# A change to a kernel

A Trainium2 kernel in raw Bass. Each change is traced through the code before it is run; then its result is given, and at the end why.

## The inputs

From the reference program:

~~~python
kernel_name = 'mk_seq_postln_d1_jaxref_r4_a4c088'
~~~

The reference program's inputs, by name, type and shape:

~~~text
L0_attn_hidden_states: float32 [2, 2048, 256]
L0_attn_w_qkv: float32 [1024, 256]
L0_attn_w_gated: float32 [512, 256]
L0_attn_w_proj: float32 [256, 512]
L0_attn_decay: float32 [8]
L0_ffn_w_gate: float32 [704, 256]
L0_ffn_w_up: float32 [704, 256]
L0_ffn_w_down: float32 [256, 704]
~~~

## The kernel

This version passes the check below. Parts that the changes do not touch are left out, as marked.

~~~python
from contextlib import ExitStack
import numpy as np
import concourse.bass as bass
from concourse import mybir
from concourse.alu_op_type import AluOpType as ALU
F32 = mybir.dt.float32
BF16 = mybir.dt.bfloat16
F32R = mybir.dt.float32r
U32 = mybir.dt.uint32
I32 = mybir.dt.int32
ACT = mybir.ActivationFunctionType
AX = mybir.AxisListType
P = 128
BATCH, SEQ, DM = 2, 2048, 256
QK, VD, HEADS = 256, 512, 8
DQ, DV = QK // HEADS, VD // HEADS
FF = 704
BLOCK = 16
KC = DM // P
CHUNKS = SEQ // P
TILES = BATCH * CHUNKS
PAIRS = QK // 2
GROUPS = 2
PER = HEADS // GROUPS
WIN = 2 * QK + 2 * VD
BANK = 512
GU = 2 * FF
GU_TILES = GU // P
VC = VD // P
# ... lines 30 to 42 left out
ROOT_K = 0.703952253 / ROOT_A
ROOT_C = 0.703952253 * 2.38924456 / ROOT_A
ROOT_1 = -(10.0 / 3.0) / ROOT_A ** 2
ROOT_2 = 5.0 / ROOT_A ** 4
POW_STEPS = 2 + P.bit_length() - 1
POW_PITCH = 264
LOOP_FROM, LOOP_TO = 3, TILES // 2 - 1
PIECES = LOOP_TO - LOOP_FROM
W4 = GU_TILES * DM + KC * FF
PIECE = W4 // PIECES
assert PIECE * PIECES == W4 and PIECE % BLOCK == 0
NORMS = HEADS + 1
ZEROED = 4
LAG = 3
NORM_STEPS = 8
# ... lines 58 to 63 stand in the diff
            return ctx.enter_context(nc.sbuf_tensor(name, shape, dt))
        def psum(name, shape):
            return ctx.enter_context(nc.psum_tensor(name, shape, F32))
        def sem(name):
            return ctx.enter_context(nc.semaphore(name))
        turn = psum("turn", [P, BANK])
# ... lines 70 to 79 stand in the diff
        w4 = sb("w4", [P, W4])
        wgu_hi = sb("wgu_hi", [P, KC, GU], F32R)
        wgu_lo = sb("wgu_lo", [P, KC, GU], F32R)
        powers = sb("powers", [HEADS, POW_PITCH])
        dcol = sb("dcol", [HEADS, 1])
        dq = sb("dq", [P, GROUPS, P])
        shared = sb("shared", [P, 7 * HEADS * P])
        def views(buffer, *shapes):
            parts, at = [], 0
            for shape in shapes:
                size = int(np.prod(shape))
                axes = "abc"[:len(shape)]
                dims = dict(zip(axes, shape))
                flat = buffer[:, at:at + size]
                parts.append(flat if len(shape) == 1 else flat.rearrange(f"p ({' '.join(axes)}) -> p {' '.join(axes)}", **dims))
# ... lines 95 to 101 stand in the diff
        xt = sb("xt", [P, 2, DM])
        tab = sb("tab", [P, 2, 2, PAIRS])
        qk_cos = sb("qk_cos", [P, 2, 2, PAIRS])
        qkT = sb("qkT", [P, 2 * GROUPS, P])
        qdT = sb("qdT", [P, GROUPS, P])
        kd = sb("kd", [P, QK])
        state = sb("state", [P, 2, GROUPS, DV])
        v_mean = sb("v_mean", [P, KC * HEADS])
        stats = sb("stats", [P, 6])
        moments = sb("moments", [P, 2, 1 + NORMS])
        var, root, rsq, fine, poly, rstd = (sb(k, [P, 2, NORMS]) for k in ("var", "root", "rsq", "fine", "poly", "rstd"))
        shift = sb("shift", [P, 2, 1])
        squares = sb("squares", [P, VD])
        opened = sb("opened", [P, 2, VD])
        gatedT_hi = sb("gatedT_hi", [P, VC * P], F32R)
        gatedT_lo = sb("gatedT_lo", [P, VC * P], F32R)
        wproj_hi = sb("wproj_hi", [P, VC, DM], F32R)
        wproj_lo = sb("wproj_lo", [P, VC, DM], F32R)
        resid = sb("resid", [P, 2, DM])
        x1 = sb("x1", [P, TILES, DM])
        def quantiser(name, cols, bufs, **given):
            return {"amax": sb(name + "_amax", [P, cols // BLOCK]), "inv": sb(name + "_inv", [P, cols // BLOCK]),
                    "scale": sb(name + "_scale", [P, bufs, cols // BLOCK]),
# ... lines 125 to 128 left out
        x_fp4 = quantiser("x", 2 * DM, 1)
        x_steps = sb("x_steps", [P, TILES, DM], BF16)
        x_scales = sb("x_scales", [P, TILES, DM // BLOCK])
        to_state = 2 * (2 * QK + 3 * VD)
        silu, h, hq, resid2, y_out, _, h_unit, h_packed = views(
            shared, (FF,), (FF,), (2, FF), (2, DM), (2, DM), (to_state - 4 * FF - 4 * DM,), (2, FF), (2, FF))
        h_steps, h_size = (h_packed[:, k].bitcast(BF16).rearrange("p (b k) -> p b k", k=FF) for k in range(2))
        (hT_hi, wdown_hi), (hT_lo, wdown_lo) = (
            views(w[:].rearrange("p c n -> p (c n)"), (2, FC * P), (FC, DM)) for w in (win_hi, win_lo))
        h_fp4 = quantiser("h", FF, 2, unit=h_unit, rounder=h_size)
        h_shifted = sem("h_shifted")
        xq = sb("xq", [P, 2, DM])
# ... lines 141 to 145 left out
        ld_const, ld_proj, ld_w4, ld_decay = (sem(s) for s in ("ld_const", "ld_proj", "ld_w4", "ld_decay"))
        ld_win = [sem(f"ld_win{j}") for j in range(WIN // BANK)]
# ... lines 148 to 159 left out
        cos_done, sin_done, rot_ready = sem("cos_done"), sem("sin_done"), sem("rot_ready")
# ... lines 161 to 163 left out
        out_done, upd_done = sem("out_done"), sem("upd_done")
        state_summed, state_placed = sem("state_summed"), sem("state_placed")
        squared, opened_ready, heads_summed, resid_stats_done, resid_summed = (
            sem(s) for s in ("squared", "opened_ready", "heads_summed", "resid_stats_done", "resid_summed"))
# ... lines 168 to 171 left out
        resid_done, x1_ready = sem("resid_done"), sem("x1_ready")
# ... lines 173 to 175 left out
        silu_done = [sem("silu0_done"), sem("silu1_done")]
        h_done = [sem("h0_done"), sem("h1_done")]
        hT_done, hT_hi_ready, hT_lo_ready, z_done = sem("hT_done"), sem("hT_hi_ready"), sem("hT_lo_ready"), sem("z_done")
        resid2_done, stats2_done, pair_step = sem("resid2_done"), sem("stats2_done"), sem("pair_step")
        pair_ready, out_ready, xq_ready = sem("pair_ready"), sem("out_ready"), sem("xq_ready")
        xt_dram = x_tok.rearrange("b (c p) k -> c b p k", p=P)
        xf_dram = x_feat.rearrange("b (k p) (c t) -> c b p k t", p=P, t=P)
        tab_dram = tables.rearrange("(c p) f w j -> c p f w j", p=P)
        out_dram = out.rearrange("b (c p) k -> c b p k", p=P)
        w4_gu = w4[:, 0:GU_TILES * DM].rearrange("p (r k) -> p r k", k=DM)
        w4_down = w4[:, GU_TILES * DM:W4].rearrange("p (r k) -> p r k", k=FF)
        raw, wproj = views(x1[:].rearrange("p t k -> p (t k)"), (KC, WIN), (VC, DM))
        GU_COLS = [(BANK * j, min(BANK, GU - BANK * j)) for j in range(3)]
        G1 = FF - BANK
        U1 = BANK - G1
# ... lines 191 to 196 stand in the diff
        spread = lambda t: t.unsqueeze(2).to_broadcast([P, t.shape[1], BLOCK])
        def need(eng, s, value):
            if not (isinstance(value, int) and value <= 0):
                eng.wait_ge(s, value)
        def both_loops(eng, body, ffn_body, finish):
            first, last = 2 * LOOP_FROM, 2 * LOOP_TO
            for n in range(-2, first):
                body(n, n % 2, None)
            with eng.Fori(LOOP_FROM, LOOP_TO) as i:
                for b in range(2):
                    body(2 * i + b, b, i - LOOP_FROM)
            for n in range(last, TILES):
                body(n, n % 2, None)
            ffn_body(-2, 0)
            ffn_body(-1, 1)
            for n in range(first):
                finish(n)
                ffn_body(n, n % 2)
            finish(first)
            with eng.Fori(LOOP_FROM, LOOP_TO) as i:
                for b in range(2):
                    ffn_body(2 * i + b, b)
            for n in range(last, TILES + 5):
                ffn_body(n, n % 2)
        def valid(n):
            return not isinstance(n, int) or 0 <= n < TILES
        def in_turn(n):
            return valid(n) and valid(n + LAG)
        def weights(n, part):
            return W_PARTS[part] if isinstance(n, int) and n == TILES - 1 else ()
# ... lines 227 to 233 stand in the diff
            return [t for t in (n - 5, n - 4) if valid(t)]
        def columns(t, n):
            if not isinstance(n, int):
                return t[:, bass.ds((n - 5) * (t.shape[1] // TILES), 2 * (t.shape[1] // TILES))]
            tiles = tiles_of(n)
            return t[:, tiles[0] * (t.shape[1] // TILES):(tiles[-1] + 1) * (t.shape[1] // TILES)]
        def width(n):
            return DM * len(tiles_of(n))
        def loads(n, b):
            return 16 * ((n - b) // 2 + 1) if isinstance(n, int) else 8 * (n - b) + 16
        block = ctx.enter_context(nc.Block())
        @block.sync
        def _(sp):
            def load_xf(c, b):
                n = 2 * c + b
                need(sp, x_hi_ready, n - 1)
                need(sp, x_lo_ready, n - 1)
                sp.dma_start(xf[:, b], xf_dram[c, b]).then_inc(ld_xf[b], 16)
            def load_xt(c, b):
                need(sp, resid_done, 2 * c + b - 1)
                sp.dma_start(xt[:, b], xt_dram[c, b]).then_inc(ld_xt[b], 16)
            def load_tab(c):
                need(sp, cos_done, 2 * c)
                need(sp, sin_done, 2 * c)
                sp.dma_start(tab[:], tab_dram[c]).then_inc(ld_tab, 16)
            load_xf(0, 0)
            sp.dma_start(dcol[:], decay.rearrange("(h a) -> h a", a=1)).then_inc(ld_decay, 16)
            load_xf(0, 1)
            load_tab(0)
            sp.dma_start(ident[:], eye).then_inc(ld_const, 16)
            sp.wait_ge(pow_step, POW_STEPS)
            sp.dma_start(pow_dram, powers[:].unsqueeze(1).to_broadcast([HEADS, P, POW_PITCH])).then_inc(pow_saved, 16)
            load_xf(1, 0)
            load_xf(1, 1)
            sp.wait_ge(pow_saved, 16)
            for g in range(GROUPS):
                src = bass.AP(tensor=pow_dram.tensor, offset=g * PER * P * POW_PITCH + P,
                             ap=[[POW_PITCH - 1, P], [P * POW_PITCH, PER], [1, P]])
                sp.dma_start(dmask[:].rearrange("p (j g) t -> p j g t", g=GROUPS)[:, :, g, :], src).then_inc(ld_mask, 16)
            for j in range(PER):
                src = bass.AP(tensor=pow_dram.tensor, offset=j * P * POW_PITCH + P + 1,
                             ap=[[0, DQ], [PER * P * POW_PITCH, GROUPS], [1, P]])
                sp.dma_start(dq[DQ * j:DQ * (j + 1)], src).then_inc(ld_mask, 16)
            sp.dma_start(wproj[:], w_proj.rearrange("(c p) n -> p c n", p=P)).then_inc(ld_proj, 16)
            sp.dma_start(w4_gu, w_gu.rearrange("(r p) k -> p r k", p=P)).then_inc(ld_w4, 16)
            sp.dma_start(w4_down, w_down.rearrange("(r p) k -> p r k", p=P)).then_inc(ld_w4, 16)
            load_tab(1)
            def load_chunk(c):
                load_xf(c + 1, 0)
                load_xf(c + 1, 1)
                load_tab(c + 1)
                for b in range(2):
                    load_xt(c - 1, b)
            load_chunk(1)
            with sp.Fori(2, CHUNKS - 1) as c:
                load_chunk(c)
            for c in (CHUNKS - 2, CHUNKS - 1):
                for b in range(2):
                    load_xt(c, b)
            def store(c, b):
                sp.wait_ge(out_ready, 2 * c + b + 1)
                sp.dma_start(out_dram[c, b], y_out[:, b]).then_inc(stored[b], 16)
            with sp.Fori(0, CHUNKS) as c:
                for b in range(2):
                    store(c, b)
            for b in range(2):
                sp.wait_ge(stored[b], 16 * CHUNKS)
        @block.scalar
        def _(act):
            for j in range(WIN // BANK):
                cols = slice(BANK * j, BANK * (j + 1))
                act.dma_start(raw[:, :, cols], w_in.rearrange("(c p) n -> p c n", p=P)[:, :, cols]).then_inc(ld_win[j], 16)
            def split_x(n, b):
                act.wait_ge(ld_xf[b], loads(n, b))
                need(act, g_done, n - 1)
                act.activation(x_hi[:, b], xf[:, b], ACT.Copy).then_inc(x_hi_ready, 1)
            def copy_gatedT(n):
                act.wait_ge(gated_turned, n + 1)
                need(act, y_done, n)
                act.activation(gatedT_hi[:], turn[:], ACT.Copy).then_inc(gatedT_ready, 1)
            def round_x_from(n):
                act.wait_ge(x_fp4["step"], FP4_STEPS // 2 * (n - 2))
                part = x_fp4["rounder"][:, 0, 0:width(n)]
                act.activation(part, part, ACT.Copy, bias=ROUNDER_FROM, scale=ROUNDER_BY).then_inc(x_fp4["rounder_ready"], 2)
            def round_w_from(piece):
                act.wait_ge(w_fp4["step"], FP4_STEPS * (piece + 1))
                part = w_fp4["rounder"][:, 0]
                act.activation(part, part, ACT.Copy, bias=ROUNDER_FROM, scale=ROUNDER_BY).then_inc(w_fp4["rounder_ready"], 1)
            def size_h(n, b):
                act.wait_ge(h_fp4["step"], H_STEPS * (n + 1))
                act.activation(h_size[:, b], h_unit[:, b], ACT.Abs, scale=SIZE_BY).then_inc(h_fp4["rounder_ready"], 1)
            def copy_qkT(n):
                act.wait_ge(turned, n + 1)
                need(act, scores_done, n)
                need(act, qd_ready, n)
                act.activation(qkT[:].rearrange("p c t -> p (c t)"), turn[:], ACT.Copy).then_inc(qkT_ready, 1)
            def copy_v(n, b):
                act.wait_ge(v_done, n + 1)
                need(act, out_done, n - 1)
                act.activation(vs[:, b], proj[:, 1], ACT.Copy).then_inc(v_copied, 1)
            def open_gate(n, b):
                act.wait_ge(g_done, n + 1)
                need(act, opened_ready, n - 1)
                act.activation(gate[:, b], proj[:, 2], ACT.Silu).then_inc(gate_ready, 1)
# ... lines 338 to 344 stand in the diff
                need(act, gated_turned, n - 1)
                for k in range(HEADS):
                    cols = slice(DV * k, DV * (k + 1))
                    last = act.activation(gated[:, b, cols], opened[:, b, cols], ACT.Copy, scale=rstd[:, b, 1 + k:2 + k])
                last.then_inc(gated_ready, 1)
            def norm_x1(n):
                act.wait_ge(joint_ready, n)
                for row, t in enumerate((n - 5, n - 4)):
                    if valid(t):
                        act.activation(x1[:, t], resid[:, 1 - row], ACT.Identity, bias=shift[:, row], scale=rstd[:, row, 0:1]).then_inc(x1_ready, 1)
            def place_state(n, b):
                act.wait_ge(state_summed, n + 1)
# ... lines 357 to 363 stand in the diff
                    copy_qkT(n)
                if valid(n):
                    open_gate(n, b)
                if valid(n + 2) and not (isinstance(n, int) and n < 0):
                    split_x(n + 2, b)
                if piece is not None and b == 1:
                    round_w_from(piece)
                if in_turn(n - LAG):
                    copy_gatedT(n - LAG)
                for group in weights(n, 0):
                    turn_weights(group)
                if carried(n - 1):
                    place_state(n - 1, 1 - b)
                if valid(n - 2):
                    normalise_heads(n - 2, b)
                if b == 1 and tiles_of(n - 1):
                    round_x_from(n - 1)
                if valid(n + 1):
                    copy_v(n + 1, 1 - b)
                if isinstance(n, int) and n == 0:
                    act.wait_ge(ld_proj, 16)
                    act.activation(wproj_hi[:], wproj, ACT.Copy).then_inc(wproj_hi_ready, 1)
                if valid(n):
                    square_heads(n)
                for group in weights(n, 1):
                    turn_weights(group)
                if b == 0 and tiles_of(n):
                    norm_x1(n)
                for group in weights(n, 2):
                    turn_weights(group)
            split_x(0, 0)
            for j in range(WIN // BANK):
                cols = slice(BANK * j, BANK * (j + 1))
                act.wait_ge(ld_win[j], 16)
                if j == 1:
                    act.wait_ge(v_centred, 1)
                act.activation(win_hi[:, :, cols], raw[:, :, cols], ACT.Copy).then_inc(win_hi_ready, 1)
            split_x(1, 1)
            def turn_weights(group):
                act.wait_ge(w_turned, group + 1)
                if group < len(GU_GROUPS):
                    c, r, m = GU_GROUPS[group]
                    act.activation(wgu_hi[:, c, P * r:P * (r + m)], proj[:, group % 3, 0:P * m], ACT.Copy).then_inc(w_hi_ready, 1)
                    return
                c = 2 * (group - len(GU_GROUPS))
                src = proj[:, group % 3]
                old = DM if c + 2 == FC else BANK
                act.activation(wdown_hi[:, c:c + 2].rearrange("p c n -> p (c n)")[:, 0:old], src[:, 0:old], ACT.Copy).then_inc(w_hi_ready, 1)
                if old < BANK:
                    act.activation(wdown_hi[F_OLD:P, c + 1], src[F_OLD:P, old:BANK], ACT.Copy).then_inc(w_hi_ready, 1)
            def split_xq(n, b):
# ... lines 415 to 417 left out
                act.activation(xq_hi[:, b].rearrange("p c t -> p (c t)"), turn[:, 0:DM], ACT.Copy).then_inc(xq_hi_ready, 1)
            def open_ffn(n, part):
                act.wait_ge(gu_done[part], n + 1)
                need(act, h_done[1], n)
                cols = (0, BANK) if part == 0 else (BANK, FF)
                act.activation(silu[:, cols[0]:cols[1]], proj[:, part, 0:cols[1] - cols[0]], ACT.Silu).then_inc(silu_done[part], 1)
            def split_h(n, b):
                act.wait_ge(hT_done, n + 1)
                need(act, z_done, n - 1)
                act.activation(hT_hi[:, b, 0:BANK], score[:, 0], ACT.Copy)
                act.activation(hT_hi[:, b, BANK:], score[:, 1, 0:FC * P - BANK], ACT.Copy).then_inc(hT_hi_ready, 1)
            def norm_out(n, b):
                act.wait_ge(pair_ready, n + 2 - b)
                need(act, stored[b], loads(n, b) - 16)
                act.activation(y_out[:, b], resid2_of(n, b), ACT.Identity, bias=pair["shift"][:, b:b + 1], scale=pair["rstd"][:, b:b + 1]).then_inc(out_ready, 1)
# ... lines 433 to 446 left out
            def finish(n):
                if n < LAG:
                    copy_gatedT(TILES - LAG + n)
# ... lines 450 to 462 left out
        @block.vector
        def _(dve):
            dve.memset(powers[:], 0.0).then_inc(zeroed, 1)
            dve.memset(state[:], 0.0).then_inc(zeroed, 1)
            dve.memset(state_bd[:], 0.0).then_inc(zeroed, 1)
            dve.memset(moments[:], 1.0).then_inc(zeroed, 1)
            dve.memset(w_fp4["scale"][:], 0.0).then_inc(w_fp4["ready"], 1)
            dve.wait_ge(zeroed, ZEROED)
            dve.memset(powers[:, P:P + 1], 1.0).then_inc(pow_step, 1)
            dve.wait_ge(ld_decay, 16)
            dve.tensor_copy(powers[:, P + 1:P + 2], dcol[:]).then_inc(pow_step, 1)
            m, steps = 1, 2
            while m < P:
                dve.wait_ge(pow_step, steps)
# ... lines 477 to 490 stand in the diff
                need(dve, turned, n - 1)
                need(dve, kd_ready, n - 1)
                half = rot[:, b].rearrange("p (w h o e) -> p w h o e", w=2, h=HEADS, o=2)
                qk_sin = proj[:, 0].rearrange("p (w o j) -> p w o j", w=2, o=2)
                part = lambda t, o: t[:, :, o].rearrange("p w (h e) -> p w h e", h=HEADS)
                dve.tensor_tensor(half[:, :, :, 0], part(qk_cos, 0), part(qk_sin, 1), ALU.subtract)
                dve.tensor_tensor(half[:, :, :, 1], part(qk_cos, 1), part(qk_sin, 0), ALU.add).then_inc(rot_ready, 1)
            def decay_q(n):
                dve.wait_ge(qkT_ready, n + 1)
                if isinstance(n, int) and n == 0:
                    dve.wait_ge(ld_mask, 16 * (GROUPS + PER))
                need(dve, out_done, n)
                dve.tensor_tensor(qdT[:].rearrange("p g t -> p (g t)"), turn[:, 0:GROUPS * P],
                                  dq[:].rearrange("p g t -> p (g t)"), ALU.mult).then_inc(qd_ready, 1)
            def decay_scores(n):
                dve.wait_ge(scores_done, n + 1)
                if isinstance(n, int) and n == 0:
                    dve.wait_ge(ld_mask, 16 * (GROUPS + PER))
                need(dve, out_done, n)
                dve.tensor_tensor(ret[:].rearrange("p (j g) t -> p j (g t)", g=GROUPS), row_scores,
                                  dmask[:].rearrange("p (j g) t -> p j (g t)", g=GROUPS), ALU.mult).then_inc(ret_ready, 1)
            def add_resid(n, b):
                dve.wait_ge(y_done, n + 1)
                dve.wait_ge(ld_xt[b], loads(n, b))
                need(dve, x1_ready, n - 1)
                dve.tensor_tensor(resid[:, b], y, xt[:, b], ALU.add).then_inc(resid_done, 1)
            def resid_stats(n, b):
                dve.wait_ge(resid_done, n + 1)
                dve.bn_stats(stats[:], resid[:, b]).then_inc(resid_stats_done, 1)
            def apply_gate(n, b):
# ... lines 521 to 527 stand in the diff
                dve.wait_ge(squared, n + 1)
                dve.tensor_reduce(moments[:, b, 2:2 + HEADS], head_cols(squares[:]), AX.X, ALU.add).then_inc(heads_summed, 1)
            def resid_moments(n, b):
                dve.bn_aggr(moments[:, b, 0:2], stats[:]).then_inc(resid_summed, 1)
            def last_moments(n, b):
                dve.wait_ge(resid_stats_done, n + 1)
                resid_moments(n, 1 - b)
            def sum_state(n, b):
                dve.wait_ge(upd_done, n + 1)
                need(dve, state_placed, n - 1)
                need(dve, state_summed, n)
                for g in range(GROUPS):
                    last = dve.scalar_tensor_tensor(state[:, b, g], state[:, b, g], dq[:, g, P - 1:P], upd[:, g], ALU.mult, ALU.add)
                last.then_inc(state_summed, 1)
            def joint_done(n):
# ... lines 543 to 545 left out
            def joint_var(n):
                if valid(n - 2):
                    dve.wait_ge(heads_summed, n)
                need(dve, resid_summed, n - 3 if not isinstance(n, int) else min(n - 3, TILES))
# ... lines 550 to 577 left out
            def joint_root(n):
                dve.wait_ge(joint_step, joint_done(n) + 8)
                need(dve, gated_ready, n - 2 if not isinstance(n, int) else min(n - 2, TILES))
# ... lines 581 to 586 left out
            def x_max(n):
                dve.wait_ge(x1_ready, n - 3 if not isinstance(n, int) else min(n - 3, TILES))
                at = slice(0, width(n) // BLOCK)
                dve.tensor_reduce(x_fp4["amax"][:, at], over_blocks(columns(x1_flat, n)), AX.X, ALU.max, apply_absolute_value=True).then_inc(
# ... lines 591 to 593 left out
            def x_scale(n):
                at = slice(0, width(n) // BLOCK)
                dve.wait_ge(x_fp4["step"], x_done(n) + 1)
                dve.tensor_scalar(columns(scales_flat, n), x_fp4["amax"][:, at], 1.0 / FP4_MAX, SCALE_MIN, ALU.mult, ALU.max)
                dve.tensor_scalar(x_fp4["inv"][:, at], x_fp4["amax"][:, at], TIE_DOWN / FP4_MAX, SCALE_MIN * TIE_DOWN,
                                  ALU.mult, ALU.max).then_inc(x_fp4["step"], 1)
            def x_inverse(n):
                at = slice(0, width(n) // BLOCK)
                dve.wait_ge(x_fp4["step"], x_done(n) + 2)
                dve.reciprocal(x_fp4["inv"][:, at], x_fp4["inv"][:, at]).then_inc(x_fp4["step"], 1)
# ... lines 604 to 616 left out
            def w_scale(piece):
                dve.wait_ge(w_fp4["ready"], piece + 1)
                dve.wait_ge(w_fp4["step"], FP4_STEPS * piece + 1)
                dve.tensor_scalar(w_fp4["scale"][:, 0], w_fp4["amax"][:], 1.0 / FP4_MAX, SCALE_MIN, ALU.mult, ALU.max)
# ... lines 621 to 634 left out
            def h_scale(n, b):
                need(dve, h_fp4["ready"], n - 1)
                dve.wait_ge(h_fp4["step"], H_STEPS * n + 1)
                dve.tensor_scalar(h_fp4["scale"][:, b], h_fp4["amax"][:], 1.0 / FP4_MAX, SCALE_MIN, ALU.mult, ALU.max)
# ... lines 639 to 650 left out
            def body(n, b, piece):
# ... lines 652 to 672 left out
                    w_exponent(piece)
                if valid(n):
                    decay_scores(n)
                if in_turn(n - LAG):
                    split_gated(n - LAG)
                for group in weights(n, 0):
                    turn_weights(group)
                if carried(n):
                    sum_state(n, b)
                if joint:
                    joint_fine_product(n)
                    joint_poly(n)
                    joint_root(n)
                    joint_shift(n)
                if x:
# ... lines 688 to 699 stand in the diff
                    add_resid(n - LAG, 1 - b)
                    resid_stats(n - LAG, 1 - b)
                if valid(n):
                    sum_squares(n, b)
                if in_turn(n - LAG):
                    resid_moments(n - LAG, b)
                if b == 0 and tiles_of(n):
                    x_max(n)
                if isinstance(n, int) and n == 0:
                    dve.wait_ge(wproj_hi_ready, 1)
                    dve.tensor_tensor(wproj_lo[:], wproj, wproj_hi[:].bitcast(F32), ALU.subtract).then_inc(wproj_lo_ready, 1)
                if isinstance(n, int) and n == 2 * LOOP_FROM - 1:
                    dve.wait_ge(ld_w4, 32)
                for group in weights(n, 2):
                    turn_weights(group)
            v_cols = raw[:, :, BANK:BANK + VD].rearrange("p c (h v) -> p c h v", v=DV)
# ... lines 716 to 719 left out
            for c in range(KC):
                last = dve.scalar_tensor_tensor(v_cols[:, c], per_head[:, c].unsqueeze(2).to_broadcast([P, HEADS, DV]), -1.0 / DV,
                                                v_cols[:, c], ALU.mult, ALU.add)
            last.then_inc(v_centred, 1)
            for j in range(WIN // BANK):
                cols = slice(BANK * j, BANK * (j + 1))
                dve.wait_ge(win_hi_ready, j + 1)
                dve.tensor_tensor(win_lo[:, :, cols], raw[:, :, cols], win_hi[:, :, cols].bitcast(F32), ALU.subtract).then_inc(win_lo_ready, 1)
            def turn_weights(group):
                dve.wait_ge(w_hi_ready, group + 1 + (group == W_GROUPS - 1))
                if group < len(GU_GROUPS):
                    c, r, m = GU_GROUPS[group]
                    cols = slice(P * r, P * (r + m))
                    dve.tensor_tensor(wgu_lo[:, c, cols], proj[:, group % 3, 0:P * m], wgu_hi[:, c, cols].bitcast(F32),
# ... lines 734 to 736 left out
                src = proj[:, group % 3]
                old = DM if c + 2 == FC else BANK
                flat = lambda t: t[:, c:c + 2].rearrange("p c n -> p (c n)")[:, 0:old]
                last = dve.tensor_tensor(flat(wdown_lo), src[:, 0:old], flat(wdown_hi).bitcast(F32), ALU.subtract)
                if old < BANK:
                    dve.tensor_tensor(wdown_lo[F_OLD:P, c + 1], src[F_OLD:P, old:BANK], wdown_hi[F_OLD:P, c + 1].bitcast(F32), ALU.subtract)
# ... lines 743 to 745 left out
            def split_h0(n, b):
                dve.wait_ge(hT_hi_ready, n + 1)
                need(dve, z_done, n - 1)
                dve.tensor_tensor(hT_lo[:, b, 0:BANK], score[:, 0], hT_hi[:, b, 0:BANK].bitcast(F32), ALU.subtract)
            def split_h1(n, b):
                dve.tensor_tensor(hT_lo[:, b, BANK:], score[:, 1, 0:FC * P - BANK], hT_hi[:, b, BANK:].bitcast(F32),
                                  ALU.subtract).then_inc(hT_lo_ready, 1)
            def add_out(n, b):
                dve.wait_ge(z_done, n + 1)
                if isinstance(n, int) and n == 0:
                    dve.wait_ge(x1_ready, TILES - LAG)
                if not (isinstance(n, int) and n >= TILES - 4):
# ... lines 758 to 801 left out
            def split_xq(n, b):
                dve.wait_ge(xq_hi_ready, n + 1)
                dve.tensor_tensor(xq_lo[:, b].rearrange("p c t -> p (c t)"), turn[:, 0:DM],
                                  xq_hi[:, b].rearrange("p c t -> p (c t)").bitcast(F32), ALU.subtract).then_inc(xq_lo_ready, 1)
            def gate_up0(n):
# ... lines 807 to 809 left out
                dve.tensor_tensor(h[:, 0:U1], proj[:, 1, G1:BANK], silu[:, 0:U1], ALU.mult).then_inc(h_done[0], 1)
            def gate_up1(n):
                dve.wait_ge(gu_done[2], n + 1)
                dve.tensor_tensor(h[:, U1:FF], proj[:, 2, 0:FF - U1], silu[:, U1:FF], ALU.mult).then_inc(h_done[1], 1)
# ... lines 814 to 817 left out
            def ffn_body(n, b):
# ... lines 819 to 823 left out
                if quant:
                    for at in h_done:
                        dve.wait_ge(at, n)
# ... lines 827 to 881 left out
            def finish(n):
                if n == 0:
                    joint_chain(TILES)
                if n < LAG:
                    split_gated(TILES - LAG + n)
# ... lines 887 to 905 left out
        def _(pool):
            def decay_k(n, b):
                pool.wait_ge(rot_ready, n + 1)
                need(pool, upd_done, n)
                if isinstance(n, int) and n == 0:
                    pool.wait_ge(ld_mask, 16 * (GROUPS + PER))
                weight = dmask[:, :, P - 1].rearrange("p (j g) -> p g j", g=GROUPS)
                for g in range(GROUPS):
                    last = pool.tensor_tensor(kd[:, P * g:P * (g + 1)].rearrange("p (j d) -> p j d", d=DQ),
                                              rot[:, b, QK + P * g:QK + P * (g + 1)].rearrange("p (j d) -> p j d", d=DQ),
                                              weight[:, g].unsqueeze(2).to_broadcast([P, PER, DQ]), ALU.mult)
# ... lines 917 to 927 left out
            def round_w4(piece):
# ... lines 929 to 934 left out
                pool.tensor_tensor(over_blocks(w4[:, bass.ds(piece * PIECE, PIECE)]), over_blocks(unit), spread(w_fp4["scale"][:, 0]),
                                   ALU.mult).then_inc(w_fp4["ready"], 1)
            def body(n, b, piece):
                if carried(n):
                    decay_k(n, b)
                if valid(n + 2) and not (isinstance(n, int) and n < 0):
# ... lines 941 to 955 left out
            def rescale_h(n, b):
                need(pool, hT_done, n - 1)
                pool.wait_ge(h_fp4["rounded"], n + 1)
                pool.tensor_tensor(over_blocks(hq[:, b]), over_blocks(h_steps[:, b]), spread(h_fp4["scale"][:, b]), ALU.mult).then_inc(h_fp4["ready"], 1)
# ... lines 960 to 974 left out
        def _(pe):
# ... lines 976 to 982 left out
            def project(n, b, part, done):
                if isinstance(n, int) and n == 0:
                    pe.wait_ge(win_lo_ready, part + 1)
                wide(proj[:, part], x_hi[:, b], x_lo[:, b], win_hi, win_lo, slice(BANK * part, BANK * (part + 1))).then_inc(done, 1)
# ... lines 987 to 994 left out
            def project_gate(n, b):
                need(pe, gate_ready, n)
                need(pe, ret_ready, n)
                project(n, b, 2, g_done)
            def turn_qk(n, b):
                pe.wait_ge(rot_ready, n + 1)
                need(pe, gatedT_lo_ready, n - LAG)
                for m in range(2 * GROUPS):
                    last = pe.transpose(turn[:, P * m:P * (m + 1)], rot[:, b, P * m:P * (m + 1)], ident[:])
                last.then_inc(turned, 1)
            def scores(n):
                pe.wait_ge(qkT_ready, n + 1)
                pe.wait_ge(v_copied, n + 1)
                pe.wait_ge(gate_ready, n + 1)
                need(pe, ret_ready, n)
                for g in range(GROUPS):
                    for j in range(PER):
                        rows = slice(DQ * j, DQ * (j + 1))
                        last = pe.matmul(row_scores[:, j, P * g:P * (g + 1)], qkT[rows, GROUPS + g], qkT[rows, g], start=True, stop=True)
                last.then_inc(scores_done, 1)
            def cross(n, b):
# ... lines 1016 to 1035 stand in the diff
                        last = pe.matmul(upd[DQ * j:DQ * (j + 1), g], kd[:, DQ * k:DQ * (k + 1)], vs[:, b, DV * k:DV * (k + 1)],
                                         start=True, stop=True)
                last.then_inc(upd_done, 1)
            def turn_gated(n, b):
                pe.wait_ge(gated_ready, n + 1)
                if isinstance(n, int) and n >= TILES - LAG:
                    pe.wait_ge(xq_lo_ready, n - (TILES - LAG) + 1)
                else:
                    pe.wait_ge(qd_ready, n + LAG + 1)
                for c in range(VC):
                    last = pe.transpose(turn[:, P * c:P * (c + 1)], gated[:, b, P * c:P * (c + 1)], ident[:])
                last.then_inc(gated_turned, 1)
            def project_out(n):
                pe.wait_ge(gatedT_lo_ready, n + 1)
# ... lines 1050 to 1056 stand in the diff
                if valid(n):
                    turn_qk(n, b)
                if valid(n + 1):
                    project_qk(n + 1, 1 - b)
                if valid(n):
                    scores(n)
                if in_turn(n - LAG):
                    turn_gated(n - LAG, 1 - b)
                if carried(n):
                    update(n, b)
                if valid(n):
                    cross(n, b)
                for group in weights(n, 0):
                    turn_weights(group)
                if valid(n + 1):
                    project_v(n + 1, 1 - b)
                if valid(n):
# ... lines 1074 to 1083 stand in the diff
            def turn_weights(group):
                if group == 0:
                    pe.wait_ge(w_fp4["ready"], PIECES + 1)
                    for left in (rot_ready, v_copied, gate_ready, ret_ready):
                        pe.wait_ge(left, TILES)
                need(pe, w_lo_ready, group - 2)
                if group < len(GU_GROUPS):
                    c, r, count = GU_GROUPS[group]
                    for m in range(count):
                        last = pe.transpose(proj[:, group % 3, P * m:P * (m + 1)], w4_gu[:, r + m, P * c:P * (c + 1)], ident[:])
                else:
                    c = 2 * (group - len(GU_GROUPS))
                    for m in range(2):
                        for r in range(KC):
                            last = pe.transpose(proj[:, group % 3, DM * m + P * r:DM * m + P * (r + 1)],
                                                w4_down[:, r, F_AT[c + m]:F_AT[c + m] + P], ident[:])
                last.then_inc(w_turned, 1)
            def gate_up(n, b, j):
                lo, width = GU_COLS[j]
                if j == 0:
                    pe.wait_ge(xq_lo_ready, n + 1)
                    if isinstance(n, int) and n == 0:
                        pe.wait_ge(w_lo_ready, W_GROUPS)
                need(pe, silu_done[0] if j == 0 else h_done[0] if j == 1 else h_done[1], n)
                wide(proj[:, j, 0:width], xq_hi[:, b], xq_lo[:, b], wgu_hi, wgu_lo, slice(lo, lo + width)).then_inc(gu_done[j], 1)
# ... lines 1109 to 1114 left out
            def turn_xq(n, b):
                pe.wait_ge(xq_ready, n + 1)
                if isinstance(n, int) and n <= LAG:
                    pe.wait_ge(gatedT_lo_ready, TILES - LAG + n)
# ... lines 1119 to 1122 left out
            def down(n, b):
                pe.wait_ge(hT_lo_ready, n + 1)
                need(pe, resid2_done, n - 1)
                if isinstance(n, int) and n == 1:
                    pe.wait_ge(resid_done, TILES)
# ... lines 1128 to 1138 left out
                    gate_up(n, b, 2)
                if valid(n - 4):
                    down(n - 4, b)
            def finish(n):
                if 1 <= n <= LAG:
                    project_out(TILES - LAG - 1 + n)
                if n < LAG:
                    turn_gated(TILES - LAG + n, (TILES - LAG + n) % 2)
            both_loops(pe, body, ffn_body, finish)
def xpos_tables():
    pair = np.arange(PAIRS, dtype=np.float64)
    scale_vec = ((2.0 * pair + 0.4 * QK) / (1.4 * QK)).astype(np.float32).astype(np.float64)
    pos = np.arange(SEQ, dtype=np.float32)
    inv_freq = (1.0 / 10000.0 ** (pair / PAIRS)).astype(np.float32)
    angle = (pos[:, None] * inv_freq[None, :]).astype(np.float64)
# ... lines 1154 to 1171 stand in the diff
        "tables": xpos_tables(),
        "eye": np.eye(P, dtype=np.float32),
    }
    ins = {k: np.ascontiguousarray(v) for k, v in ins.items()}
    nc = bacc.Bacc("TRN2", target_bir_lowering=False, num_devices=1)
    args = [nc.dram_tensor(f"in_{k}", v.shape, F32, kind="ExternalInput").ap() for k, v in ins.items()]
    pow_dram = nc.dram_tensor("pow_dram", (HEADS, P, POW_PITCH), F32, kind="Internal").ap()
    out = nc.dram_tensor("out", x.shape, F32, kind="ExternalOutput").ap()
    retention_ffn(nc, *args, pow_dram, out)
    r = run_bass_kernel_spmd(nc, [{f"in_{k}": v for k, v in ins.items()}], core_ids=[0])
    return r.results[0]["out"]
~~~

## The check

Each version is built for the chip and then run in the instruction-level simulator with its race detector on. The run must end, and the outputs must be finite and agree with the reference within bounds. A version can fail by a data race, a semaphore race, a deadlock, NaN or inf, wrong values, a read of memory that it has not written, or a refusal by the build. The simulator fills memory that was never written with NaN and refuses most reads of bytes that still belong to an earlier tile. The race detector takes semaphore waits and drains, with what follows from them, as order. Queue order serves between TensorE's matmuls and transposes, except in the row-tile case below; on another engine it does not order a compute instruction's write after an earlier compute instruction's read, whatever the distance. It also counts as data races, when nothing orders them, two engines on one PSUM bank and 32-partition quadrant, reads included; two matmuls from different row tiles of one tiling mode into one bank and quadrant; and two Pool instructions in which different Q7 cores both read or both write the same 16 partitions, the cores being counted from each operand's start partition. A wait on an engine's compute instruction covers its earlier compute instructions. Most reads of SBUF or PSUM bytes last written under another tensor's name are refused, padding included.

## Change 1, to the kernel above

~~~diff
--- before.py
+++ after.py
@@ -58,6 +58,10 @@
 PAIR_STEPS = 10
 def slot(h):
     return 2 * (h % PER) + h // PER
+def place(h):
+    g, j = divmod(h, PER)
+    return PER * (j // 2) + 2 * g + j % 2
+HEAD_AT = sorted(range(HEADS), key=place)
 def retention_ffn(nc, x_tok, x_feat, w_in, w_proj, w_gu, w_down, decay, tables, eye, pow_dram, out):
     with ExitStack() as ctx:
         def sb(name, shape, dt=F32):
@@ -70,10 +74,10 @@
         wide_banks = psum("wide_banks", [P, 5, BANK])
         proj, score = wide_banks[:, 0:3], wide_banks[:, 3:5]
         row_scores = wide_banks[:, 1:5, 0:GROUPS * P]
-        mixed = psum("mixed", [P, BANK])
-        upd_y = psum("upd_y", [P, GROUPS * DV + DM])
-        upd = upd_y[:, 0:GROUPS * DV].rearrange("p (g v) -> p g v", v=DV)
-        y = upd_y[:, GROUPS * DV:]
+        mixed_banks = psum("mixed_banks", [P, 2, BANK])
+        mixed = mixed_banks[:, :, DM:BANK]
+        y = mixed_banks[:, 0, 0:DM]
+        upd = mixed_banks[:, 1, 0:GROUPS * DV].rearrange("p (g v) -> p g v", v=DV)
         ident = sb("ident", [P, P])
         win_hi = sb("win_hi", [P, KC, WIN], F32R)
         win_lo = sb("win_lo", [P, KC, WIN], F32R)
@@ -95,7 +99,7 @@
                 at += size
             return parts
         rot, vs, gate, gated, state_bd, ret, dmask = views(
-            shared, (2, 2 * QK), (2, VD), (2, VD), (2, VD), (2, GROUPS, PER * DV), (HEADS, P), (HEADS, P))
+            shared, (2, 2 * QK), (2, VD), (2, VD), (2, VD), (2, GROUPS, 2 * DV), (HEADS, P), (HEADS, P))
         xf = sb("xf", [P, 2, KC, P])
         x_hi = sb("x_hi", [P, 2, KC, P], F32R)
         x_lo = sb("x_lo", [P, 2, KC, P], F32R)
@@ -191,6 +195,7 @@
         GU_GROUPS = [(c, r, min(4, GU_TILES - r)) for c in range(KC) for r in range(0, GU_TILES, 4)]
         W_GROUPS = len(GU_GROUPS) + FC // 2
         W_PARTS = [range(0, 3), range(3, 5), range(5, W_GROUPS)]
+        halves = lambda t: t.rearrange("p (r c) -> p r c", r=2)
         head_cols = lambda t: t.rearrange("p (h v) -> p h v", v=DV)
         x1_flat, steps_flat, scales_flat = (t[:].rearrange("p t k -> p (t k)") for t in (x1, x_steps, x_scales))
         over_blocks = lambda t: t.rearrange("p (b e) -> p b e", e=BLOCK)
@@ -227,7 +232,7 @@
         def resid2_of(n, b):
             return (resid if isinstance(n, int) and n // 2 == TILES // 2 - 2 else resid2)[:, b]
         def z_of(b):
-            return (y if b else mixed[:, 0:DM])
+            return mixed_banks[:, 1 - b, 0:DM]
         def carried(n):
             return valid(n) and valid(n + BATCH)
         def tiles_of(n):
@@ -338,7 +343,7 @@
             def square_heads(n):
                 act.wait_ge(out_done, n + 1)
                 need(act, heads_summed, n)
-                act.activation(squares[:], mixed[:], ACT.Square, scale=DV ** -0.5).then_inc(squared, 1)
+                act.activation(halves(squares[:]), mixed, ACT.Square, scale=DV ** -0.5).then_inc(squared, 1)
             def normalise_heads(n, b):
                 act.wait_ge(rstd_ready, n + 2 - b)
                 act.wait_ge(opened_ready, n + 1)
@@ -357,7 +362,7 @@
                 act.wait_ge(out_done, n + 1)
                 for j in range(PER):
                     rows = slice(DQ * j, DQ * (j + 1))
-                    last = act.activation(state_bd[rows, b, :, DV * j:DV * (j + 1)], state[rows, b], ACT.Copy)
+                    last = act.activation(state_bd[rows, b, :, DV * (j % 2):DV * (j % 2 + 1)], state[rows, b], ACT.Copy)
                 last.then_inc(state_placed, 1)
             def body(n, b, piece):
                 if valid(n):
@@ -477,14 +482,17 @@
                 dve.tensor_scalar(powers[:, P + 1 + m:P + 1 + 2 * m], powers[:, P + 1:P + 1 + m], powers[:, P + m:P + m + 1],
                                   None, ALU.mult).then_inc(pow_step, 1)
                 m, steps = 2 * m, steps + 1
-            def rotate_products(n, b):
+            def by_table(f):
+                return tab[:, f].unsqueeze(2).to_broadcast([P, 2, 2, PAIRS])
+            def rotate_cos(n, b):
                 dve.wait_ge(qk_done, n + 1)
                 dve.wait_ge(ld_tab, loads(n, b))
                 need(dve, rot_ready, n)
                 fresh = proj[:, 0].rearrange("p (w o j) -> p w o j", w=2, o=2)
-                by = lambda f: tab[:, f].unsqueeze(2).to_broadcast([P, 2, 2, PAIRS])
-                dve.tensor_tensor(qk_cos[:], fresh, by(0), ALU.mult).then_inc(cos_done, 1)
-                dve.tensor_tensor(fresh, fresh, by(1), ALU.mult).then_inc(sin_done, 1)
+                dve.tensor_tensor(qk_cos[:], fresh, by_table(0), ALU.mult).then_inc(cos_done, 1)
+            def rotate_sin(n):
+                fresh = proj[:, 0].rearrange("p (w o j) -> p w o j", w=2, o=2)
+                dve.tensor_tensor(fresh, fresh, by_table(1), ALU.mult).then_inc(sin_done, 1)
             def rotate_sum(n, b):
                 dve.wait_ge(cos_done, n + 1)
                 dve.wait_ge(sin_done, n + 1)
@@ -521,7 +529,7 @@
                 dve.wait_ge(squared, n + 1)
                 dve.wait_ge(gate_ready, n + 1)
                 need(dve, gated_ready, n - 1)
-                dve.tensor_tensor(opened[:, b], mixed[:], gate[:, b], ALU.mult).then_inc(opened_ready, 1)
+                dve.tensor_tensor(halves(opened[:, b]), mixed, halves(gate[:, b]), ALU.mult).then_inc(opened_ready, 1)
             def sum_squares(n, b):
                 need(dve, resid_stats_done, n - LAG + 1)
                 need(dve, joint_ready, n - b)
@@ -688,12 +696,17 @@
                     x_unit(n - 1)
                     x_exponent(n - 1)
                 if valid(n + 1):
-                    rotate_products(n + 1, 1 - b)
+                    rotate_cos(n + 1, 1 - b)
+                    if b == 0:
+                        rotate_sin(n + 1)
+                if valid(n):
+                    apply_gate(n, b)
+                if valid(n + 1):
+                    if b == 1:
+                        rotate_sin(n + 1)
                     rotate_sum(n + 1, 1 - b)
                 if w and b == 0:
                     w_max(piece)
-                if valid(n):
-                    apply_gate(n, b)
                 for group in weights(n, 1):
                     turn_weights(group)
                 if in_turn(n - LAG):
@@ -1016,20 +1029,26 @@
                 pe.wait_ge(qd_ready, n + 1)
                 need(pe, state_placed, n - 1)
                 need(pe, opened_ready, n)
+                need(pe, resid_done, n - LAG)
                 for g in range(GROUPS):
-                    pe.matmul(mixed[:, PER * DV * g:PER * DV * (g + 1)], qdT[:, g], state_bd[:, b, g],
-                              start=g == 0, stop=False, skip_group_check=True)
+                    for r in range(2):
+                        rows = slice(2 * DQ * r, 2 * DQ * (r + 1))
+                        pe.matmul(mixed[:, r, 2 * DV * g:2 * DV * (g + 1)], qdT[rows, g], state_bd[rows, b, g],
+                                  start=g == 0, stop=False, skip_group_check=True)
             def mix(n, b):
                 pe.wait_ge(ret_ready, n + 1)
+                if carried(n):
+                    pe.wait_ge(state_summed, n + 1)
                 for k in range(HEADS):
-                    last = pe.matmul(mixed[:, DV * k:DV * (k + 1)], ret[:, slot(k)], vs[:, b, DV * k:DV * (k + 1)],
-                                     start=False, stop=k == HEADS - 1, skip_group_check=True)
+                    r, at = place(k) // PER, place(k) % PER
+                    last = pe.matmul(mixed[:, r, DV * at:DV * (at + 1)], ret[:, slot(k)], vs[:, b, DV * k:DV * (k + 1)],
+                                     start=False, stop=k >= HEADS - 2, skip_group_check=True)
                 last.then_inc(out_done, 1)
             def update(n, b):
                 pe.wait_ge(kd_ready, n + 1)
                 pe.wait_ge(v_copied, n + 1)
                 need(pe, state_summed, n)
-                need(pe, resid_done, n - LAG)
+                need(pe, opened_ready, n)
                 for g in range(GROUPS):
                     for j in range(PER):
                         k = PER * g + j
@@ -1050,7 +1069,7 @@
                 if isinstance(n, int) and n == 0:
                     pe.wait_ge(wproj_lo_ready, 1)
                 need(pe, resid_done, n)
-                pe.wait_ge(state_summed, n + LAG + 1 if not isinstance(n, int) else min(n + LAG + 1, TILES - BATCH))
+                pe.wait_ge(opened_ready, n + LAG + 1 if not isinstance(n, int) else min(n + LAG + 1, TILES))
                 accumulate(y, [(t[:, P * c:P * (c + 1)], w[:, c]) for t, w in
                                ((gatedT_hi, wproj_hi), (gatedT_hi, wproj_lo), (gatedT_lo, wproj_hi)) for c in range(VC)]).then_inc(y_done, 1)
             def body(n, b, piece):
@@ -1074,10 +1093,10 @@
                     mix(n, b)
                 for group in weights(n, 1):
                     turn_weights(group)
+                if valid(n + 1):
+                    project_gate(n + 1, 1 - b)
                 if in_turn(n - LAG):
                     project_out(n - LAG)
-                if valid(n + 1):
-                    project_gate(n + 1, 1 - b)
                 for group in weights(n, 2):
                     turn_weights(group)
             pe.wait_ge(ld_const, 16)
@@ -1154,18 +1173,20 @@
     scale = scale_vec[None, :] ** (pos[:, None].astype(np.float64) / 512.0)
     by = (scale * DQ ** -0.5, 1.0 / scale)
     return np.stack([np.stack([f(angle) * s for s in by], 1) for f in (np.cos, np.sin)], 1).astype(np.float32)
+def in_places(rows):
+    return rows.reshape(HEADS, DV, DM)[HEAD_AT].reshape(VD, DM)
 def kernel(L0_attn_hidden_states, L0_attn_w_qkv, L0_attn_w_gated, L0_attn_w_proj, L0_attn_decay,
            L0_ffn_w_gate, L0_ffn_w_up, L0_ffn_w_down):
     import concourse.bacc as bacc
     from concourse.bass_utils import run_bass_kernel_spmd
     x = np.asarray(L0_attn_hidden_states)
     wqkv = np.asarray(L0_attn_w_qkv)
-    rows = [wqkv[o + e:o + QK:2] for o in (0, QK) for e in (0, 1)] + [wqkv[2 * QK:], np.asarray(L0_attn_w_gated)]
+    rows = [wqkv[o + e:o + QK:2] for o in (0, QK) for e in (0, 1)] + [wqkv[2 * QK:], in_places(np.asarray(L0_attn_w_gated))]
     ins = {
         "x_tok": x,
         "x_feat": x.transpose(0, 2, 1),
         "w_in": np.concatenate(rows, 0).T,
-        "w_proj": np.asarray(L0_attn_w_proj).T,
+        "w_proj": in_places(np.asarray(L0_attn_w_proj).T),
         "w_gu": np.concatenate([np.asarray(L0_ffn_w_gate), np.asarray(L0_ffn_w_up)], 0),
         "w_down": np.asarray(L0_ffn_w_down),
         "decay": np.asarray(L0_attn_decay),
~~~

### Trace

1. The diff, hunk by hunk.
 - `place` and `HEAD_AT`: a new order of the heads.
 - PSUM: `mixed` (one bank) and `upd_y` become `mixed_banks` [P, 2, 512]. `mixed` is columns 256..511 of both banks, `y` is columns 0..255 of bank 0, and `upd` is columns 0..127 of bank 1.
 - `state_bd` shrinks to (2, GROUPS, 2*DV). `halves` is new, and `z_of(b)` becomes bank 1-b.
 - ACT: `square_heads` reads two halves; `place_state` uses column block j % 2.
 - DVE: `rotate_products` is split in two, `apply_gate` reads two halves and moves earlier.
 - PE: `cross` uses 64-row tiles and gains `resid_done`. `mix` uses `place` and gains `state_summed`. `update` swaps `resid_done` for `opened_ready`. `project_out` swaps `state_summed` for `opened_ready`. `project_gate` goes ahead of `project_out`.
 - Host: the rows of the gate weight and of `w_proj` are permuted.

2. Head order. `place` for k = 0..7 gives 0, 1, 4, 5, 2, 3, 6, 7. In `mix`, k = 2 writes r = 1, at = 0; k = 4 writes r = 0, at = 2; k = 7 writes r = 1, at = 3. `cross` for group g, half r covers columns `2 * DV * g` to `2 * DV * (g + 1)`, which hold heads j = 2r and 2r+1 of group g. `place_state` puts row strip j at block j % 2, so strip 3 (rows 96..127) lands at columns 64..127 of half 1. These agree. The gate rows and `w_proj` rows follow `HEAD_AT`, and the per-head sums run on places, so squares, gate, norm and projection use one order. The values are consistent.

3. Space in `shared`. The views take 1024 for each of rot, vs, gate and gated, 512 for state_bd, then 1024 + 1024: 6656 of 7168. `to_state` = 2*(512 + 1536) = 4096, still where state_bd starts; the FFN views end at 4096 + 2816 = 6912. `memset(state_bd[:], 0.0)` covers the smaller view. This closes.

4. Row tiles. Does `cross` send two row tiles into one bank? Half r uses rows 64r..64r+63 and writes bank r only, for both g. Tile 0 meets bank 0 and tile 1 meets bank 1, so the two never share a bank. `mix` contracts all 128 rows, a different tiling mode.

5. Written bits. `start=g == 0` clears the whole bank per half, as the Trainium skill's PSUM page says of the first matmul. For n: `update(n)` finishes its single-matmul groups in bank 1, then `cross` clears both banks, writes g = 0 as start, and g = 1 overwrites on clear bits. `project_v` goes elsewhere, and `mix` accumulates. `project_out` clears bank 0 only after `mix`. No open group loses its bits, and cleared bits leave the data of `upd` and `y` in place.

6. Bank 0, `y` against `mixed`. Does `project_out(n-3)` write bank 0 while DVE or ACT still reads `mixed`? It waits `opened_ready` for n+1, so `apply_gate(n)` is done, and that had waited `squared` n+1. Does `cross(n)` write bank 0 while `add_resid` reads `y`? `need(pe, resid_done, n - LAG)` covers `add_resid(n-4)`, the last one before it. For n = 3 the value is 0 and no projection has yet run. Closed.

7. Bank 1, `update` against the readers of `mixed`. `update(n)` writes bank 1 after `need(pe, opened_ready, n)`, which covers `apply_gate(n-1)` and with it `square_heads(n-1)`. Closed.

8. Bank 1, `sum_state` against the PE writes that follow `update`. The PE body runs `update(n, b)` and then `cross(n, b)`. `update` ends with `last.then_inc(upd_done, 1)`. DVE then runs `sum_state(n)`: `dve.wait_ge(upd_done, n + 1)`, and reads `upd[:, g]` on all 128 partitions of bank 1. `mix` has the new line `pe.wait_ge(state_summed, n + 1)`, so `mix` stays clear of that read. Does `cross` stay clear as well?
 Its waits are `qd_ready` n+1, `state_placed` n-1, `opened_ready` n and `resid_done` n-3. Its second matmul (g = 0, r = 1) writes `mixed[:, 1, 0:128]`, bank 1, all four quadrants.

9. Each wait of `cross` at n = 0: `qd_ready` >= 1 comes from `decay_q(0)`; the others are at or below 0 and drop out. `decay_q` is absent from the printed body from `decay_scores` on, so its call lies in the left-out earlier lines, ahead of `sum_state` on DVE; its completion says nothing of `sum_state(0)`. At n = 10: `state_placed` >= 9 covers `place_state(8)`, which needs `sum_state(8)`; `opened_ready` >= 10 covers `apply_gate(9)`, before `sum_state(10)`; `resid_done` >= 7 covers `add_resid(6)`, earlier too. None reaches `sum_state(n)`.

10. The other direction: could `sum_state(n)` be held until `cross(n)` is finished? It waits `upd_done` n+1, raised by `update`, which is earlier than `cross` on PE, and `state_placed` n-1 and `state_summed` n. DVE work ahead of it waits `scores_done` n+1 and the gated transposes, all issued before `update`. `out_done` n+1 is first waited by the work on `mixed`, after `sum_state`. So nothing orders the DVE read and the PE write in either direction. Before the change `mixed` had a bank of its own, so `cross` shared no bank with `upd`.

11. The columns are disjoint (0..127 against 256..511), but the check counts two engines on one bank and quadrant, reads included. The Trainium skill's PSUM page says the same: disjoint columns of one bank still collide. With n = 0 to 29 carried, the pair is met first at n = 0.

12. Remaining places. `rotate_sin` on odd n follows `apply_gate(n)`, which needs `mix(n)`; `mix(n)` depends on `sum_state(n)`, ahead of it on DVE. `project_out(n-3)` waits `apply_gate(n)`, which precedes `add_resid(n-3)` on DVE, so no cycle appears. `project_gate(n+1)` needs `gate_ready` n+1 and `ret_ready` n+1, both met by then. The FFN waits on z are partly left out.

13. Forecast: the head order, bits, row tiles and deadlock questions close. The bank 1 pair `cross(n)` and `sum_state(n)` is unordered from the first tile, so the race detector is expected to report a PSUM bank conflict.

Verdict before the run: it fails with a data race (chance of passing: 5 in 100).

### Result

The version failed with a data race.

~~~text
PsumBankConflict: PSUM bank conflict (core 0): DVE READ(mixed_banks) and the earlier PE WRITE(mixed_banks) both use PSUM bank 7, partitions 0-31, and nothing orders them: the earlier instruction is PE instruction #48 and engine DVE is only synchronized with PE instructions through #44.
Prior Instruction I-2440 :  PE Matmult out=[dt.float32@mixed_banks_set+896:[[1024, 128], [1, 128]]] in=[dt.float32@shared_set+462976:[[7168, 64], [1, 128]], dt.float32@qdT_set+16512:[[256, 64], [1, 128]]] start_tensor_calc=False stop_tensor_calc=False tile_size=(64, 128) tile_position=(64, 0) 
Current Instruction I-887 : DVE TensorScalarPtr wait:S[upd_done]>=1 out=[dt.float32@state_set:[[256, 128], [1, 64]]] in=[dt.float32@state_set:[[256, 128], [1, 64]], dt.float32@dq_set+127:[[256, 128], [1, 1]], dt.float32@mixed_banks_set+512:[[1024, 128], [1, 64]]] op0=AluOpType.mult reverse0=False op1=AluOpType.add reverse1=False apply_transpose=False is_tensor_scalar_addr=False is_scalar_tensor_tensor=True is_tensor_tensor_scan=False negate_second_output=False 
~~~

## Trying a fix

Steps 8 to 11 found it. PE #48 is `cross(0)`'s g = 0 half at offset 896, bank 7; DVE's `sum_state(0)` reads `upd` at offset 512, while PE is known only through #44. `cross` needs the `state_summed` wait that `mix` takes too late.

~~~diff
--- before.py
+++ after.py
@@ -1031,4 +1031,6 @@
                 need(pe, opened_ready, n)
                 need(pe, resid_done, n - LAG)
+                if carried(n):
+                    pe.wait_ge(state_summed, n + 1)
                 for g in range(GROUPS):
                     for r in range(2):
@@ -1038,6 +1040,4 @@
             def mix(n, b):
                 pe.wait_ge(ret_ready, n + 1)
-                if carried(n):
-                    pe.wait_ge(state_summed, n + 1)
                 for k in range(HEADS):
                     r, at = place(k) // PER, place(k) % PER
~~~

`cross(n)` now starts after the last read of `upd` for n, and `mix(n)` follows it on PE. The printed waits ahead of `sum_state(n)` rest on work issued before `cross(n)`, so no cycle is visible; n = 30 and 31 skip the wait. Left-out DVE lines are a small risk. Another is the stop flags: k = 6 and 7 both land in half 1, so bank 0's group gets none. Passing is more likely. Chance of passing: 85 in 100.

The patched version passed the check.

The pass confirms that the `state_summed` wait ahead of `cross` cures the pair and builds no deadlock; no chip run was made. It gives up the overlap of `cross(n)` and `project_v(n + 1)` with `sum_state(n)`. "`cross(0)`'s g = 0 half at offset 896" is false: 896 = 512 + 256 + 128 is g = 1, r = 1. The stop flags of `mix` stay as they were; the forecast allowed for left-out DVE lines.

## Why change 1 failed

The rule, in the check and the Trainium skill's PSUM page: two engines on one bank and quadrant conflict when nothing orders them, reads included, disjoint columns too. Before change 1 `mixed` had its own bank, so the wait on `state_summed` was not needed ahead of `cross`. That page says the hardware does not arbitrate: an overlap raises `PSUM_COLLISION`, and colliding readers mostly get wrong data. A chip run would be exposed (not run).

The trace in hindsight. The forecast before the run was right. Steps 8 to 11 decided it and hold. Step 8 named the g = 0, r = 1 matmul; the report names g = 1, r = 1 of the same four. Step 9 rested on left-out lines for the place of `decay_q`, and step 10 in part on the left-out `split_gated`. The patched version keeps the bank layout and the 64-row tiles of steps 4 to 7 and passes, which supports them for the simulator only.

To carry over. When PSUM tensors are moved into one bank, take every two accesses to that bank by different engines that share a 32-partition quadrant, reads and disjoint columns included, and check that waits order them one way or the other. A wait on the producer does not cover a later PE write to the same bank.
